# A change to a kernel

A Trainium2 kernel in raw Bass. Each change is traced through the code before it is run; then its result is given, and at the end why.

## The inputs

From the reference program:

~~~python
kernel_name = 'mk_adaln_ffn_d2_seqx_r8_1f5007'
~~~

The reference program's inputs, by name, type and shape:

~~~text
x: float32 [64, 32, 512]
cond_128: float32 [64, 128]
fside_S_0: float32 [32]
L0_cond_weight: float32 [32, 8, 9]
L0_cond_c_weight: float32 [32, 128]
L0_ffn_weight: float32 [512, 512]
L1_cond_W0: float32 [128, 128]
L1_cond_b0: float32 [128]
L1_cond_W1: float32 [128, 128]
L1_cond_b1: float32 [128]
L1_cond_W2: float32 [128, 8]
L1_cond_b2: float32 [8]
L1_cond_weight: float32 [8, 32, 32, 1]
L1_cond_bias_k: float32 [8, 32]
L1_ffn_kernel: bool [512, 512]
L1_ffn_scale: float32 []
~~~

## The kernel

This version passes the check below. Parts that the changes do not touch are left out, as marked.

~~~python
from contextlib import ExitStack
import concourse.bass as bass
from concourse import mybir
P = 128
F32 = mybir.dt.float32
F32R = mybir.dt.float32r
F16 = mybir.dt.float16
U8 = mybir.dt.uint8
ALU = mybir.AluOpType
ACT = mybir.ActivationFunctionType
AX_X = mybir.AxisListType.X
QMAX = 127.0
HALF_BIAS = 1536.0
ROUND = 1.5 * 2.0 ** 23 + 0x6600
TINY = 1.2e-38
def adaln_ffn(nc, x, cond, fside, conv_w, cond_w, ffn0_w, w0, b0, w1, b1, w2, b2, mix_w, mix_b,
              ffn1_w, ffn1_scale, out):
    B, C, L = x.shape
    D = cond.shape[1]
    _, CG, TAPS = conv_w.shape
    G = C // CG
    NK = w2.shape[1]
    NB = P // C
    NT = B // NB
    LC = L // P
    PAD = TAPS // 2
    SH = 2
    MS = (TAPS + 1) // SH
    CH = C // 2
    GH = G // 2
    NR = P // (CH * SH)
    HL = L // SH
    XW = L + 2 * PAD
    OL = P // C
    OH = C // OL
    NQ = B * C // 512
    NX = 2
    NX1 = 6
    NH = 3
    WARM = (7, 3)
    assert D == P and CH * SH == C and NR == 4 and MS * SH == TAPS + 1 and NT == 16 and NQ == 4
    x_rows = x.rearrange("b c l -> (b c) l")
    out_rows = out.rearrange("b c l -> (b c) l")
    with ExitStack() as ctx:
        def sb(name, shape, dt=F32):
            return ctx.enter_context(nc.sbuf_tensor(name, shape, dt))
        def sem(name):
            return ctx.enter_context(nc.semaphore(name))
        ident = sb("ident", [P, P])
        ident_h = sb("ident_h", [P, P], F16)
        ones = sb("ones", [P, P])
        ones_r = sb("ones_r", [2, P], F32R)
        half_col = sb("half_col", [P, 1])
        table_col = sb("table_col", [P, 2])
        group_mask = sb("group_mask", [C, G])
        fold = sb("fold", [C, CH])
        row_mask = sb("row_mask", [P, 2 * NR])
        low_high = sb("low_high", [P, 2])
        ident_p = sb("ident_p", [P, P], F16)
        conv_pad = sb("conv_pad", [C, CG, TAPS + 3])
        conv_spread = sb("conv_spread", [C, SH, MS, G, CG, SH])
        conv_st = sb("conv_st", [P, MS, CH, SH])
        fside_row = sb("fside_row", [1, C])
        fside_rep = sb("fside_rep", [1, C, SH])
        bias_col = sb("bias_col", [P, 2, NT])
        cond_raw = sb("cond_raw", [B, D])
        cond_w_raw = sb("cond_w_raw", [C, D])
# ... lines 68 to 78 left out
        w0_sb = sb("w0_sb", [D, P])
        w1_sb = sb("w1_sb", [P, P])
# ... lines 81 to 93 left out
        mix = sb("mix", [P, NT, P])
        xs = sb("xs", [P, NX, 2, NB, XW])
        ysb = sb("ysb", [P, 4, 2, HL])
        row_max = sb("row_max", [P, 2, 2, 2])
        row_swap = sb("row_swap", [P, 2, 2, 2])
        row_both = sb("row_both", [P, 2, 2, 2])
        c_scale = sb("c_scale", [P, 2, 2, 2])
        c_inv = sb("c_inv", [P, 2, 2, 2])
        n_scale = sb("n_scale", [P, 2, 2, 2])
        n_high = sb("n_high", [P, 2, 2])
        a_scale = sb("a_scale", [P, NT])
        rounded = sb("rounded", [P, 4, 2, HL])
        xq = sb("xq", [P, 2, 4 * P], F16)
# ... lines 107 to 113 left out
        ps = ctx.enter_context(nc.psum_tensor("ps", [P, 8, 512], F32))
        Y = [ps[:, r, :] for r in range(NR)]
        TURN, ACC, Z, FIN = ps[:, 4, :], ps[:, 5, :], ps[:, 6, :], ps[:, 7, :]
        SMALL = Z
        QTURN = [ACC, TURN]
        warm_set = sem("warm_set"); pads_set = sem("pads_set"); consts_set = sem("consts_set")
# ... lines 120 to 126 left out
        w0_in = sem("w0_in"); b0_in = sem("b0_in"); w1_in = sem("w1_in"); b1_in = sem("b1_in")
# ... lines 128 to 138 left out
        wq_ready = sem("wq_ready"); wsc_mm = sem("wsc_mm"); wsc_ready = sem("wsc_ready")
        x_in = [[sem(f"x_in{s}{q}") for q in range(2)] for s in range(NX)]
        xr_in = [sem(f"xr_in{s}") for s in range(4)]
        stored = [sem(f"stored{s}") for s in range(4)]
        conv_done = sem("conv_done"); y_ready = sem("y_ready"); max_done = sem("max_done")
        swap_done = sem("swap_done"); both_done = sem("both_done"); cscale_done = sem("cscale_done")
        cinv_done = sem("cinv_done"); nscale_done = sem("nscale_done"); nhigh_done = sem("nhigh_done")
        ascale_done = sem("ascale_done"); quant_done = sem("quant_done"); turn_done = sem("turn_done")
        xq_ready = sem("xq_ready"); ffn0_done = sem("ffn0_done"); delta_ready = sem("delta_ready")
        x1_ready = sem("x1_ready"); mix_done = sem("mix_done"); z_ready = sem("z_ready")
        hi_ready = sem("hi_ready"); lo_ready = sem("lo_ready"); ffn1_done = sem("ffn1_done")
        res_ready = sem("res_ready")
        def need(eng, s, value):
            if value > 0:
                eng.wait_ge(s, value)
        def slot(t):
            return t // 4 % NX
        def mix_block(b, ol):
            return mix[C * b:C * (b + 1), :, C * b + ol:C * (b + 1):OL]
        def agg_block(b, ol):
            return FIN[C * ol:C * (ol + 1), :].rearrange("p (o t b) -> p b t o", o=OH, b=NB)[:, b]
        block = ctx.enter_context(nc.Block())
# ... lines 161 to 203 left out
        def _(pe):
            def warm(n):
                for _ in range(n):
                    pe.matmul(ACC[:, 0:P], ones[:], ones[:], start=True, stop=True)
            def hidden1():
                pe.wait_ge(w0_in, 16)
                pe.matmul(SMALL[:, 0:B], w0_sb[:], cond_T[:, 0:B], start=True, stop=True).then_inc(h_mm, 1)
            def hidden2():
                pe.wait_ge(h_ready, 1)
                pe.wait_ge(w1_in, 16)
                pe.matmul(SMALL[:, B:2 * B], w1_sb[:], hid[:, 0, :], start=True, stop=True).then_inc(h_mm, 1)
            def logits():
                pe.wait_ge(h_ready, 2)
                pe.wait_ge(w2_in, 16)
                pe.matmul(SMALL[0:B, 2 * B:2 * B + NK], hid[:, 1, :], w2_sb[:], start=True, stop=True)\
                  .then_inc(logits_mm, 1)
            def ffn0_weights(a):
                pe.wait_ge(q_rounded, a + 1)
                need(pe, wq_ready, a - 1)
                for ih in range(2):
                    for p in range(2):
                        first = 4 * P * ih + 2 * p
                        mm = pe.transpose(QTURN[a % 2].bitcast(F16)[:, P * (2 * ih + p):P * (2 * ih + p + 1)],
                                          q_round[:, a, :].bitcast(F16)[:, first:first + 4 * P - 3:4], ident_h[:])
                mm.then_inc(q_turned, 1)
            def ffn0_scales():
                pe.wait_ge(wq_ready, LC)
                for a in range(LC):
                    mm = pe.matmul(TURN[:, P * a:P * (a + 1)], q_max[:, 1, a:a + 1].to_broadcast([P, P]), ident[:],
                                   start=True, stop=True)
                mm.then_inc(wsc_mm, 1)
            def attention():
                pe.wait_ge(att_ready, 1)
                pe.transpose(SMALL[0:NK, 3 * B:4 * B], att[:, 2, :], ident[0:B, 0:B]).then_inc(att_turned, 1)
            def mixing_weights():
                pe.wait_ge(att_copied, 1)
                pe.wait_ge(mixk_in, 16)
                pe.wait_ge(mixb_in, 16)
                pe.matmul(SMALL[0:B, 4 * B:4 * B + C], att_T[:], mixb[:], start=True, stop=True).then_inc(aggb_mm, 1)
                for h in range(OH):
                    mm = pe.matmul(FIN[:, B * h:B * (h + 1)],
                                   mixk[:, OL * h:OL * (h + 1), :].rearrange("k o c -> k (o c)"), att_T[:],
                                   start=True, stop=True)
                mm.then_inc(agg_mm, 1)
            def spread_bias(n, last_turn):
                pe.wait_ge(aggb_rows, 32)
                pe.wait_ge(consts_set, 2)
                need(pe, xq_ready, last_turn + 1)
                pe.matmul(TURN, ones_r[:], aggb_row[:, 512 * n:512 * (n + 1)], start=True, stop=True).then_inc(bc_mm, 1)
            def conv_inputs(n, qs):
                for q in qs:
                    pe.wait_ge(x_in[n % NX][q], 64 * (n // NX + 1))
                need(pe, y_ready, 2 * (4 * n + 2 * qs[0]))
            def conv_step(n, qs, m):
                for r in range(NR):
                    for j in range(NB):
                        mm = pe.matmul(Y[r][C * j:C * (j + 1), HL * qs[0]:HL * (qs[-1] + 1)],
                                       conv_st[C * r:C * (r + 1), m].rearrange("k o p -> k (o p)"),
                                       xs[C * r:C * (r + 1), n % NX, qs[0]:qs[-1] + 1, j, SH * m:SH * m + L - 1:SH],
                                       start=(m == 0), stop=(m == MS - 1), tile_position=(C * r, C * j))
                return mm
# ... lines 265 to 269 left out
            def turn_tile(t):
                pe.wait_ge(quant_done, t + 1)
                need(pe, xq_ready, t)
                if t in (4, 5, 6):
                    pe.wait_ge(bc_copied, t - 2)
                for g in range(2):
                    for ih in range(2):
                        first = 2 * P * ih
                        turned = TURN[:, 2 * P * ih:2 * P * (ih + 1)].rearrange("i (p j g o) -> i g p j o", p=SH, j=NB, g=2)
                        mm = pe.matmul(turned[:, g], rounded[:, t % 4, g, :].bitcast(F16)[:, first:first + 2 * P:2],
                                       ident_p[:], start=True, stop=True)
                mm.then_inc(turn_done, 1)
            def ffn0_tile(t):
                pe.wait_ge(xq_ready, t + 1)
                need(pe, delta_ready, t)
                for c in range(LC):
                    mm = pe.matmul(ACC, xq[:, t % 2, P * c:P * (c + 1)], wq[:, c, :], start=(c == 0), stop=(c == LC - 1))
                mm.then_inc(ffn0_done, 1)
# ... lines 288 to 294 left out
            def ffn1_tile(t):
# ... lines 296 to 300 left out
                for c in range(LC):
                    mm = pe.matmul(FIN, z_lo[:, t % NH, P * c:P * (c + 1)], sign[:, c, :], start=False,
                                   stop=(c == LC - 1))
                mm.then_inc(ffn1_done, 1)
            pe.wait_ge(warm_set, 1)
            warm(WARM[0])
            pe.wait_ge(fold_ready, 1)
            pe.wait_ge(spread_ready, SH * SH)
            for p in range(SH):
                for m in range(MS):
                    for h in range(2):
                        at = CH * (MS * p + m)
                        mm = pe.matmul(FIN[64 * h:64 * (h + 1), at:at + CH],
                                       conv_spread[:, p, m].rearrange("o g c s -> o (g c s)"), fold[:],
                                       start=True, stop=True, tile_position=(0, 64 * h))
            mm.then_inc(conv_turned, 1)
            pe.wait_ge(ident_ready, 1)
            pe.wait_ge(cond_in, 16)
            pe.wait_ge(cond_w_in, 16)
            pe.transpose(TURN[:, 0:B], cond_raw[:], ident[0:B, 0:B])
            pe.transpose(TURN[:, B:B + C], cond_w_raw[:], ident[0:C, 0:C]).then_inc(cond_turned, 1)
            warm(WARM[1])
            pe.wait_ge(cond_copied, 2)
            hidden1()
            pe.wait_ge(fside_copied, 1)
            for g in range(2):
                for j in range(NB):
                    pe.matmul(FIN[C * j:C * (j + 1), 256 + NT * g:256 + NT * (g + 1)],
                              cond_wT[:, CH * g:CH * (g + 1)].rearrange("d o p -> d (o p)"),
                              cond_T[:, j:B:NB], start=True, stop=False, tile_position=(0, C * j))
                for j in range(NB):
                    mm = pe.matmul(FIN[C * j:C * (j + 1), 256 + NT * g:256 + NT * (g + 1)],
                                   fside_rep[:, CH * g:CH * (g + 1)].rearrange("a o p -> a (o p)"),
                                   ones[0:1, 0:NT], start=False, stop=True, tile_position=(0, C * j))
            mm.then_inc(ctx_ready, 1)
            hidden2()
            conv_inputs(0, [0])
            pe.wait_ge(conv_copied, 1)
            for m in range(MS):
                mm = conv_step(0, [0], m)
                if m == 1:
                    logits()
            mm.then_inc(conv_done, 1)
            attention()
            pe.wait_ge(ident_h_ready, 2)
            ffn0_weights(0)
            ffn0_weights(1)
            pe.wait_ge(bias_copied, 1)
            mixing_weights()
            ffn0_weights(2)
            ffn0_weights(3)
            conv(0, [1])
            ffn0_scales()
            pe.wait_ge(wsc_ready, 1)
            turn_tile(0)
            ffn0_tile(0)
            turn_tile(1)
            spread_bias(0, 1)
            ffn0_tile(1)
            pe.wait_ge(agg_copied, 2)
            mix_tile(0)
            pe.wait_ge(bc_copied, 1)
            pe.wait_ge(sign_ready, 1)
            for t in range(4, NT + 5):
                if t % 2 == 0 and t < NT:
# ... lines 366 to 377 left out
        def _(dve):
            dve.memset(conv_pad[:], 0.0).then_inc(pad_zeroed, 1)
            dve.memset(xs[:].rearrange("p n q b w -> p (n q b) w")[:, :, 0:PAD], 0.0).then_inc(pads_set, 1)
            dve.memset(xs[:].rearrange("p n q b w -> p (n q b) w")[:, :, PAD + L - 1:XW], 0.0).then_inc(pads_set, 1)
            dve.memset(ones[:], 1.0).then_inc(warm_set, 1)
            dve.memset(ones_r[:].bitcast(F32), 1.0).then_inc(consts_set, 1)
            dve.memset(half_col[:], -HALF_BIAS).then_inc(consts_set, 1)
            def conv_weights():
                dve.wait_ge(ident_ready, 1)
                dve.tensor_tensor(fold[:], ident[0:C, 0:CH], ident[0:C, CH:C], ALU.add).then_inc(fold_ready, 1)
                dve.wait_ge(mask_ready, 1)
                dve.wait_ge(conv_in, 16)
# ... lines 390 to 395 left out
                           .then_inc(spread_ready, 1)
            def conv_copy():
                dve.wait_ge(conv_turned, 1)
                dve.tensor_copy(conv_st[:], FIN[:, 0:SH * MS * CH].rearrange("k (p m o) -> k m o p", p=SH, m=MS))\
                   .then_inc(conv_copied, 1)
            def conv_bias():
                dve.wait_ge(ctx_ready, 1)
                dve.tensor_copy(bias_col[:], FIN[:, 256:256 + 2 * NT].rearrange("r (g t) -> r g t", g=2)).then_inc(bias_copied, 1)
            def ffn0_maximum(a):
                dve.wait_ge(q_in[a], 16)
                dve.tensor_reduce(q_max[:, 0, a:a + 1], q_raw[:, a, :], AX_X, ALU.max, apply_absolute_value=True)\
                   .then_inc(q_maxima, 1)
            def ffn0_inverses(h):
                a = slice(2 * h, 2 * h + 2)
                dve.wait_ge(q_maxima, 2 * h + 2)
                dve.tensor_scalar(q_max[:, 2, a], q_max[:, 0, a], 1.0 / QMAX, TINY, ALU.mult, ALU.max).then_inc(q_floored, 1)
                dve.tensor_scalar(q_max[:, 1, a], q_max[:, 0, a], 1.0 / QMAX, None, ALU.mult).then_inc(q_scales, 1)
                dve.wait_ge(q_floored, h + 1)
                dve.reciprocal(q_inv[:, a], q_max[:, 2, a]).then_inc(q_inverted, 1)
            def ffn0_scales():
                dve.wait_ge(wsc_mm, 1)
                dve.tensor_copy(w_scale[:], TURN).then_inc(wsc_ready, 1)
            def softmax_first():
                dve.wait_ge(logits_mm, 1)
                dve.wait_ge(b2_in, 16)
                dve.tensor_tensor(att[:, 0, :], SMALL[0:B, 2 * B:2 * B + NK], b2_rows[:], ALU.add).then_inc(soft_step, 1)
                dve.wait_ge(soft_step, 1)
                dve.tensor_reduce(att_s[:, 0:1], att[:, 0, :], AX_X, ALU.max).then_inc(soft_step, 1)
                dve.wait_ge(soft_step, 2)
                dve.tensor_scalar(att_s[:, 1:2], att_s[:, 0:1], -1.0, None, ALU.mult).then_inc(soft_step, 1)
            def softmax_second():
                dve.wait_ge(exp_ready, 1)
                dve.reciprocal(att_s[:, 3:4], att_s[:, 2:3]).then_inc(soft_step, 1)
                dve.wait_ge(soft_step, 4)
                dve.tensor_scalar(att[:, 2, :], att[:, 1, :], att_s[:, 3:4], None, ALU.mult).then_inc(att_ready, 1)
            def attention_copy():
                dve.wait_ge(att_turned, 1)
                dve.tensor_copy(att_T[:], SMALL[0:NK, 3 * B:4 * B]).then_inc(att_copied, 1)
# ... lines 434 to 439 left out
            def mixing_weights():
                dve.wait_ge(mix_zeroed, 1)
                dve.wait_ge(agg_mm, 1)
                for b in range(NB):
                    last = dve.tensor_copy(mix_block(b, OL - 1), agg_block(b, OL - 1))
                last.then_inc(agg_copied, 1)
            def maxima(t):
                q, h = t // 2 % 2, t % 2
                dve.wait_ge(y_ready, 2 * t + 2)
                need(dve, quant_done, t - 3)
                dve.tensor_reduce(row_max[:, q, h, :], ysb[:, t % 4], AX_X, ALU.max, apply_absolute_value=True)\
                   .then_inc(max_done, 1)
            def scales(t, n):
                q, hs = t // 2 % 2, slice(t % 2, t % 2 + n)
                flat = lambda a: a[:, q, hs, :].rearrange("r h g -> r (h g)")
                done = t + n
                dve.wait_ge(max_done, done)
                dve.stream_shuffle(flat(row_swap), flat(row_max), [i ^ 1 for i in range(32)]).then_inc(swap_done, n)
                dve.wait_ge(swap_done, done)
                dve.scalar_tensor_tensor(out=flat(row_both), in0=flat(row_max), scalar=QMAX * TINY, in1=flat(row_swap),
                                         op0=ALU.max, op1=ALU.max).then_inc(both_done, n)
                dve.wait_ge(both_done, done)
                dve.tensor_scalar(flat(c_scale), flat(row_both), 1.0 / QMAX, None, ALU.mult).then_inc(cscale_done, n)
                dve.wait_ge(cscale_done, done)
                dve.reciprocal(flat(c_inv), flat(c_scale)).then_inc(cinv_done, n)
                dve.stream_shuffle(flat(n_scale), flat(c_scale), [2 * (i % 16) for i in range(32)]).then_inc(nscale_done, n)
                dve.wait_ge(nscale_done, done)
                dve.tensor_scalar(n_high[:, q, hs], n_scale[:, q, hs, 1], low_high[:, 1:2], None, ALU.mult)\
                   .then_inc(nhigh_done, n)
                dve.wait_ge(nhigh_done, done)
                dve.scalar_tensor_tensor(out=a_scale[:, t:t + n], in0=n_scale[:, q, hs, 0], scalar=low_high[:, 0:1],
                                         in1=n_high[:, q, hs], op0=ALU.mult, op1=ALU.add).then_inc(ascale_done, n)
            def dequantise(t):
                dve.wait_ge(ffn0_done, t + 1)
                dve.wait_ge(ascale_done, t + 1)
                need(dve, x1_ready, t - 1)
                dve.scalar_tensor_tensor(out=delta[:, t % 2, :], in0=ACC, scalar=a_scale[:, t:t + 1],
                                         in1=w_scale[:], op0=ALU.mult, op1=ALU.mult).then_inc(delta_ready, 1)
            def mix_bias(t):
                dve.wait_ge(mix_done, t + 1)
# ... lines 480 to 485 left out
            def result(t):
                dve.wait_ge(ffn1_done, t + 1)
                need(dve, stored[t % 4], 16 * (t // 4))
                dve.scalar_tensor_tensor(out=res[:, t % 4, :], in0=FIN, scalar=scale_col[:, 0:1],
                                         in1=x1[:, t % NX1, :], op0=ALU.mult, op1=ALU.add).then_inc(res_ready, 1)
            conv_weights()
            conv_copy()
            dve.wait_ge(cond_turned, 1)
            dve.tensor_copy(cond_T[:], TURN[:, 0:B]).then_inc(cond_copied, 1)
            dve.tensor_copy(cond_wT[:], TURN[:, B:B + C].unsqueeze(2).to_broadcast([D, C, SH])).then_inc(cond_copied, 1)
            dve.wait_ge(fside_in, 16)
            dve.tensor_copy(fside_rep[:], fside_row[:].unsqueeze(2).to_broadcast([1, C, SH])).then_inc(fside_copied, 1)
            conv_bias()
            ffn0_maximum(0)
            ffn0_maximum(1)
            ffn0_inverses(0)
            softmax_first()
            ffn0_maximum(2)
            softmax_second()
            ffn0_maximum(3)
            ffn0_inverses(1)
            attention_copy()
            dve.wait_ge(rowm_ready, 1)
            dve.tensor_reduce(low_high[:], row_mask[:].rearrange("r (k h) -> r h k", h=2), AX_X, ALU.add)\
               .then_inc(low_high_ready, 1)
            dve.wait_ge(low_high_ready, 1)
            maxima(0)
            maxima(1)
            scales(0, 2)
            mixed_bias()
            mixing_weights()
            ffn0_scales()
            maxima(2)
            maxima(3)
            scales(2, 2)
            dequantise(0)
            dequantise(1)
            dve.wait_ge(scale_in, 16)
            for t in range(4, NT + 5):
                if 0 <= t - 4 < NT:
                    mix_bias(t - 4)
                if t % 2 == 0 and t < NT:
                    maxima(t)
                if t % 2 == 1 and t < NT:
                    scales(t - 1, 2)
                if t - 5 >= 0:
                    result(t - 5)
                if t % 2 == 0 and t < NT:
# ... lines 534 to 536 left out
        @block.scalar
        def _(act):
            act.dma_start(cond_raw[:], cond).then_inc(cond_in, 16)
            act.dma_start(cond_w_raw[:], cond_w).then_inc(cond_w_in, 16)
            act.dma_start(w0_sb[:], w0).then_inc(w0_in, 16)
            act.dma_start(b0_col[:], b0.rearrange("(c a) -> c a", a=1)).then_inc(b0_in, 16)
            act.dma_start(w1_sb[:], w1).then_inc(w1_in, 16)
            act.dma_start(b1_col[:], b1.rearrange("(c a) -> c a", a=1)).then_inc(b1_in, 16)
            act.wait_ge(consts_set, 2)
            act.activation(table_col[:, 0:1], half_col[:], ACT.Gelu).then_inc(gelu_table, 1)
            def hidden(n, bias_in, bias):
                act.wait_ge(h_mm, n + 1)
                act.wait_ge(bias_in, 16)
                act.activation(hid[:, n, :], SMALL[:, B * n:B * (n + 1)], ACT.Gelu, bias=bias).then_inc(h_ready, 1)
            def ffn0_weights(a):
                act.wait_ge(q_turned, a + 1)
                act.activation(wq[:, :, P * a:P * (a + 1)],
                               QTURN[a % 2].bitcast(F16)[:, 0:L].rearrange("p (c f) -> p c f", c=LC),
                               ACT.Identity, bias=half_col[:, 0:1]).then_inc(wq_ready, 1)
# ... lines 556 to 559 left out
            def mixing_weights():
                act.wait_ge(mix_zeroed, 1)
                act.wait_ge(agg_mm, 1)
                for ol in range(OL - 1):
                    for b in range(NB):
                        last = act.activation(mix_block(b, ol), agg_block(b, ol), ACT.Copy)
                last.then_inc(agg_copied, 1)
            def spread_bias(n):
                act.wait_ge(bc_mm, n + 1)
                act.activation(aggb_bc[:, 4 * n:4 * (n + 1), :].rearrange("p t r -> p (t r)"), TURN, ACT.Copy)\
                   .then_inc(bc_copied, 1)
            def convolved(t, g):
                act.wait_ge(conv_done, t // 2 + 1)
                act.wait_ge(bias_copied, 1)
                need(act, quant_done, t - 3)
                act.activation(ysb[:, t % 4, g, :], Y[2 * (t % 2) + g][:, HL * (t // 2 % 2):HL * (t // 2 % 2 + 1)],
                               ACT.Identity, bias=bias_col[:, g, t:t + 1]).then_inc(y_ready, 1)
            def quantised(t):
                act.wait_ge(turn_done, t + 1)
                need(act, ffn0_done, t - 1)
                act.activation(xq[:, t % 2, :], TURN, ACT.Identity, bias=half_col[:, 0:1])\
                   .then_inc(xq_ready, 1)
            def high_part(t):
                act.wait_ge(z_ready, t + 1)
                need(act, ffn1_done, t - NH + 1)
                act.activation(z_hi[:, t % NH, :], z[:, t % 2, :], ACT.Copy).then_inc(hi_ready, 1)
            hidden(0, b0_in, b0_col[:, 0:1])
            hidden(1, b1_in, b1_col[:, 0:1])
            exponentials()
            convolved(0, 0)
# ... lines 590 to 593 left out
            ffn0_weights(1)
            ffn0_weights(2)
            ffn0_weights(3)
            mixing_weights()
            act.wait_ge(aggb_lo, 1)
            for h in range(2):
                act.dma_start(aggb_row[h:h + 1, :].bitcast(F32).rearrange("a (b o) -> a b o", b=B),
                              aggb[:, h, :].bitcast(F32)).then_inc(aggb_rows, 16)
            convolved(2, 0)
            convolved(2, 1)
            quantised(0)
            convolved(3, 0)
            convolved(3, 1)
            quantised(1)
# ... lines 608 to 623 left out
                    convolved(t + 1, 1)
        @block.gpsimd
        def _(pool):
            nc.gpsimd.memset(ident[:], 0.0).then_inc(ident_part, 1)
            pool.wait_ge(ident_part, 1)
            nc.gpsimd.affine_select(out=ident[:], in_=ident[:], compare_op=ALU.not_equal, fill=1.0, base=0,
                                    pattern=[[-1, P]], channel_multiplier=1).then_inc(ident_ready, 1)
            nc.gpsimd.memset(group_mask[:], 1.0).then_inc(mask_part, 1)
            pool.wait_ge(mask_part, 1)
            nc.gpsimd.affine_select(out=group_mask[:], in_=group_mask[:], compare_op=ALU.is_ge, fill=0.0, base=0,
                                    pattern=[[-CG, G]], channel_multiplier=1).then_inc(mask_part, 1)
            pool.wait_ge(mask_part, 2)
            nc.gpsimd.affine_select(out=group_mask[:], in_=group_mask[:], compare_op=ALU.is_ge, fill=0.0,
                                    base=CG - 1, pattern=[[CG, G]], channel_multiplier=-1).then_inc(mask_ready, 1)
            pool.dma_start(fside_row[:], fside.rearrange("(a c) -> a c", a=1)).then_inc(fside_in, 16)
            pool.dma_start(w2_sb[:], w2).then_inc(w2_in, 16)
            pool.dma_start(b2_rows[:], b2.partition_broadcast(B)).then_inc(b2_in, 16)
            pool.dma_start(mixk[:], mix_w).then_inc(mixk_in, 16)
            pool.dma_start(mixb[:], mix_b).then_inc(mixb_in, 16)
            pool.wait_ge(ident_ready, 1)
            nc.gpsimd.tensor_copy(ident_h[:], ident[:]).then_inc(ident_h_ready, 1)
            nc.gpsimd.tensor_copy(ident_p[:].rearrange("k (p o) -> k p o", p=SH), ident[:].rearrange("k (o p) -> k p o", p=SH))\
              .then_inc(ident_h_ready, 1)
# ... lines 647 to 651 left out
            nc.gpsimd.affine_select(out=row_mask[:], in_=row_mask[:], compare_op=ALU.is_ge, fill=0.0,
                                    base=CH - 1, pattern=[[CH, 2 * NR]], channel_multiplier=-1).then_inc(rowm_ready, 1)
            nc.gpsimd.memset(mix[:], 0.0).then_inc(mix_zeroed, 1)
            for a in range(LC):
                pool.wait_ge(q_inverted, a // 2 + 1)
                nc.gpsimd.tensor_scalar(q_round[:, a, :], q_raw[:, a, :], q_inv[:, a:a + 1], ROUND, ALU.mult, ALU.add)\
                  .then_inc(q_rounded, 1)
            def quantise(t):
                q, h = t // 2 % 2, t % 2
                pool.wait_ge(cinv_done, t + 1)
                pool.wait_ge(y_ready, 2 * t + 2)
                need(pool, turn_done, t - 3)
                for g in range(2):
                    last = nc.gpsimd.tensor_scalar(rounded[:, t % 4, g, :], ysb[:, t % 4, g, :], c_inv[:, q, h, g:g + 1], ROUND,
                                                   ALU.mult, ALU.add)
                last.then_inc(quant_done, 1)
            def first_sum(t):
                pool.wait_ge(delta_ready, t + 1)
                pool.wait_ge(xr_in[t % 4], 16 * (t // 4 + 1))
                need(pool, res_ready, t - NX1 + 1)
                nc.gpsimd.tensor_tensor(x1[:, t % NX1, :], xr[:, t % 4, :], delta[:, t % 2, :], ALU.add)\
                  .then_inc(x1_ready, 1)
            def low_part(t):
                pool.wait_ge(hi_ready, t + 1)
                need(pool, ffn1_done, t - NH + 1)
                nc.gpsimd.tensor_tensor(z_lo[:, t % NH, :], z[:, t % 2, :], z_hi[:, t % NH, :].bitcast(F32), ALU.subtract)\
                  .then_inc(lo_ready, 1)
            quantise(0)
            quantise(1)
            pool.wait_ge(sign_in, 16)
            nc.gpsimd.tensor_scalar(sign[:], sign_raw[:], 2.0, -1.0, ALU.mult, ALU.add).then_inc(sign_ready, 1)
            quantise(2)
            quantise(3)
            first_sum(0)
            first_sum(1)
            for t in range(4, NT + 5):
                if 0 <= t - 4 < NT:
                    low_part(t - 4)
                if t % 2 == 1 and t < NT:
                    quantise(t - 1)
                    quantise(t)
                if 2 <= t - 2 < NT:
                    first_sum(t - 2)
_INS = ['x', 'cond_128', 'fside_S_0', 'L0_cond_weight', 'L0_cond_c_weight', 'L0_ffn_weight', 'L1_cond_W0',
        'L1_cond_b0', 'L1_cond_W1', 'L1_cond_b1', 'L1_cond_W2', 'L1_cond_b2', 'L1_cond_weight',
        'L1_cond_bias_k', 'L1_ffn_kernel', 'L1_ffn_scale']
def kernel(**inputs):
# ... lines 699 to 704 left out
    for name in _INS:
# ... lines 706 to 711 left out
        args.append(nc.dram_tensor(f"in_{name}_dram", a.shape, _mybir.dt.from_np(a.dtype), kind="ExternalInput").ap())
    out = nc.dram_tensor("out_0_dram", arrays["in_x_dram"].shape, _mybir.dt.float32, kind="ExternalOutput").ap()
# ... lines 714 to 717 left out
~~~

## The check

Each version is built for the chip and then run in the instruction-level simulator with its race detector on. The run must end, and the outputs must be finite and agree with the reference within bounds. A version can fail by a data race, a semaphore race, a deadlock, NaN or inf, wrong values, a read of memory that it has not written, or a refusal by the build. The simulator fills memory that was never written with NaN and refuses most reads of bytes that still belong to an earlier tile.

## Change 1, to the kernel above

~~~diff
--- before.py
+++ after.py
@@ -37,7 +37,6 @@
     NX = 2
     NX1 = 6
     NH = 3
-    WARM = (7, 3)
     assert D == P and CH * SH == C and NR == 4 and MS * SH == TAPS + 1 and NT == 16 and NQ == 4
     x_rows = x.rearrange("b c l -> (b c) l")
     out_rows = out.rearrange("b c l -> (b c) l")
@@ -50,6 +49,7 @@
         ident_h = sb("ident_h", [P, P], F16)
         ones = sb("ones", [P, P])
         ones_r = sb("ones_r", [2, P], F32R)
+        ones_h = sb("ones_h", [P, 512], F16)
         half_col = sb("half_col", [P, 1])
         table_col = sb("table_col", [P, 2])
         group_mask = sb("group_mask", [C, G])
@@ -61,7 +61,7 @@
         conv_spread = sb("conv_spread", [C, SH, MS, G, CG, SH])
         conv_st = sb("conv_st", [P, MS, CH, SH])
         fside_row = sb("fside_row", [1, C])
-        fside_rep = sb("fside_rep", [1, C, SH])
+        fside_rep = sb("fside_rep", [1, 2, NB, CH, SH])
         bias_col = sb("bias_col", [P, 2, NT])
         cond_raw = sb("cond_raw", [B, D])
         cond_w_raw = sb("cond_w_raw", [C, D])
@@ -94,13 +94,13 @@
         mix = sb("mix", [P, NT, P])
         xs = sb("xs", [P, NX, 2, NB, XW])
         ysb = sb("ysb", [P, 4, 2, HL])
-        row_max = sb("row_max", [P, 2, 2, 2])
-        row_swap = sb("row_swap", [P, 2, 2, 2])
-        row_both = sb("row_both", [P, 2, 2, 2])
-        c_scale = sb("c_scale", [P, 2, 2, 2])
-        c_inv = sb("c_inv", [P, 2, 2, 2])
-        n_scale = sb("n_scale", [P, 2, 2, 2])
-        n_high = sb("n_high", [P, 2, 2])
+        row_max = sb("row_max", [P, 3, 8])
+        row_both = sb("row_both", [P, 8])
+        c_one = sb("c_one", [P, 8])
+        c_inv = sb("c_inv", [P, 8])
+        n_both = sb("n_both", [P, 8])
+        n_scale = sb("n_scale", [P, 8])
+        n_high = sb("n_high", [P, 4])
         a_scale = sb("a_scale", [P, NT])
         rounded = sb("rounded", [P, 4, 2, HL])
         xq = sb("xq", [P, 2, 4 * P], F16)
@@ -141,8 +141,9 @@
         xr_in = [sem(f"xr_in{s}") for s in range(4)]
         stored = [sem(f"stored{s}") for s in range(4)]
         conv_done = sem("conv_done"); y_ready = sem("y_ready"); max_done = sem("max_done")
-        swap_done = sem("swap_done"); both_done = sem("both_done"); cscale_done = sem("cscale_done")
-        cinv_done = sem("cinv_done"); nscale_done = sem("nscale_done"); nhigh_done = sem("nhigh_done")
+        swap_done = sem("swap_done"); both_done = sem("both_done"); cone_done = sem("cone_done")
+        cinv_done = sem("cinv_done"); nboth_done = sem("nboth_done"); nscale_done = sem("nscale_done")
+        nhigh_done = sem("nhigh_done"); floor_set = sem("floor_set")
         ascale_done = sem("ascale_done"); quant_done = sem("quant_done"); turn_done = sem("turn_done")
         xq_ready = sem("xq_ready"); ffn0_done = sem("ffn0_done"); delta_ready = sem("delta_ready")
         x1_ready = sem("x1_ready"); mix_done = sem("mix_done"); z_ready = sem("z_ready")
@@ -153,6 +154,10 @@
                 eng.wait_ge(s, value)
         def slot(t):
             return t // 4 % NX
+        def conv_turns():
+            return FIN[0:2 * C, 0:SH * MS * CH].rearrange("k (p m o) -> k m o p", p=SH, m=MS)
+        def four(t, n=2):
+            return slice(2 * (t % 4), 2 * (t % 4 + n))
         def mix_block(b, ol):
             return mix[C * b:C * (b + 1), :, C * b + ol:C * (b + 1):OL]
         def agg_block(b, ol):
@@ -204,7 +209,7 @@
         def _(pe):
             def warm(n):
                 for _ in range(n):
-                    pe.matmul(ACC[:, 0:P], ones[:], ones[:], start=True, stop=True)
+                    pe.matmul(ACC, ones_h[:, 0:P], ones_h[:], start=True, stop=True)
             def hidden1():
                 pe.wait_ge(w0_in, 16)
                 pe.matmul(SMALL[:, 0:B], w0_sb[:], cond_T[:, 0:B], start=True, stop=True).then_inc(h_mm, 1)
@@ -247,7 +252,7 @@
                 mm.then_inc(agg_mm, 1)
             def spread_bias(n, last_turn):
                 pe.wait_ge(aggb_rows, 32)
-                pe.wait_ge(consts_set, 2)
+                pe.wait_ge(consts_set, 3)
                 need(pe, xq_ready, last_turn + 1)
                 pe.matmul(TURN, ones_r[:], aggb_row[:, 512 * n:512 * (n + 1)], start=True, stop=True).then_inc(bc_mm, 1)
             def conv_inputs(n, qs):
@@ -303,63 +308,67 @@
                                    stop=(c == LC - 1))
                 mm.then_inc(ffn1_done, 1)
             pe.wait_ge(warm_set, 1)
-            warm(WARM[0])
+            warm(9)
             pe.wait_ge(fold_ready, 1)
             pe.wait_ge(spread_ready, SH * SH)
             for p in range(SH):
                 for m in range(MS):
-                    for h in range(2):
-                        at = CH * (MS * p + m)
-                        mm = pe.matmul(FIN[64 * h:64 * (h + 1), at:at + CH],
-                                       conv_spread[:, p, m].rearrange("o g c s -> o (g c s)"), fold[:],
-                                       start=True, stop=True, tile_position=(0, 64 * h))
+                    at = CH * (MS * p + m)
+                    mm = pe.matmul(FIN[0:2 * C, at:at + CH], conv_spread[:, p, m].rearrange("o g c s -> o (g c s)"),
+                                   fold[:], start=True, stop=True)
             mm.then_inc(conv_turned, 1)
             pe.wait_ge(ident_ready, 1)
             pe.wait_ge(cond_in, 16)
             pe.wait_ge(cond_w_in, 16)
             pe.transpose(TURN[:, 0:B], cond_raw[:], ident[0:B, 0:B])
             pe.transpose(TURN[:, B:B + C], cond_w_raw[:], ident[0:C, 0:C]).then_inc(cond_turned, 1)
-            warm(WARM[1])
+            warm(3)
             pe.wait_ge(cond_copied, 2)
             hidden1()
+            pe.wait_ge(conv_copied, 2)
             pe.wait_ge(fside_copied, 1)
             for g in range(2):
                 for j in range(NB):
-                    pe.matmul(FIN[C * j:C * (j + 1), 256 + NT * g:256 + NT * (g + 1)],
+                    pe.matmul(FIN[C * j:C * (j + 1), NT * g:NT * (g + 1)],
                               cond_wT[:, CH * g:CH * (g + 1)].rearrange("d o p -> d (o p)"),
                               cond_T[:, j:B:NB], start=True, stop=False, tile_position=(0, C * j))
-                for j in range(NB):
-                    mm = pe.matmul(FIN[C * j:C * (j + 1), 256 + NT * g:256 + NT * (g + 1)],
-                                   fside_rep[:, CH * g:CH * (g + 1)].rearrange("a o p -> a (o p)"),
-                                   ones[0:1, 0:NT], start=False, stop=True, tile_position=(0, C * j))
+                mm = pe.matmul(FIN[:, NT * g:NT * (g + 1)], fside_rep[:, g].rearrange("a j o p -> a (j o p)"),
+                               ones[0:1, 0:NT], start=False, stop=True)
             mm.then_inc(ctx_ready, 1)
+            warm(2)
             hidden2()
+            warm(4)
+            logits()
+            warm(4)
             conv_inputs(0, [0])
-            pe.wait_ge(conv_copied, 1)
             for m in range(MS):
                 mm = conv_step(0, [0], m)
-                if m == 1:
-                    logits()
+                if m == 2:
+                    attention()
             mm.then_inc(conv_done, 1)
-            attention()
+            pe.wait_ge(bias_copied, 1)
+            mixing_weights()
             pe.wait_ge(ident_h_ready, 2)
             ffn0_weights(0)
             ffn0_weights(1)
-            pe.wait_ge(bias_copied, 1)
-            mixing_weights()
             ffn0_weights(2)
             ffn0_weights(3)
-            conv(0, [1])
             ffn0_scales()
-            pe.wait_ge(wsc_ready, 1)
-            turn_tile(0)
+            warm(6)
+            conv_inputs(0, [1])
+            for m in range(MS):
+                if m == 3:
+                    pe.wait_ge(wsc_ready, 1)
+                    turn_tile(0)
+                mm = conv_step(0, [1], m)
+            mm.then_inc(conv_done, 1)
             ffn0_tile(0)
             turn_tile(1)
             spread_bias(0, 1)
             ffn0_tile(1)
             pe.wait_ge(agg_copied, 2)
+            pe.wait_ge(bc_copied, 1)
             mix_tile(0)
-            pe.wait_ge(bc_copied, 1)
             pe.wait_ge(sign_ready, 1)
             for t in range(4, NT + 5):
                 if t % 2 == 0 and t < NT:
@@ -379,9 +388,11 @@
             dve.memset(conv_pad[:], 0.0).then_inc(pad_zeroed, 1)
             dve.memset(xs[:].rearrange("p n q b w -> p (n q b) w")[:, :, 0:PAD], 0.0).then_inc(pads_set, 1)
             dve.memset(xs[:].rearrange("p n q b w -> p (n q b) w")[:, :, PAD + L - 1:XW], 0.0).then_inc(pads_set, 1)
-            dve.memset(ones[:], 1.0).then_inc(warm_set, 1)
+            dve.memset(ones_h[:], 1.0).then_inc(warm_set, 1)
+            dve.memset(half_col[:], -HALF_BIAS).then_inc(consts_set, 1)
             dve.memset(ones_r[:].bitcast(F32), 1.0).then_inc(consts_set, 1)
-            dve.memset(half_col[:], -HALF_BIAS).then_inc(consts_set, 1)
+            dve.memset(ones[:], 1.0).then_inc(consts_set, 1)
+            dve.memset(row_max[:, 2, :], QMAX * TINY).then_inc(floor_set, 1)
             def conv_weights():
                 dve.wait_ge(ident_ready, 1)
                 dve.tensor_tensor(fold[:], ident[0:C, 0:CH], ident[0:C, CH:C], ALU.add).then_inc(fold_ready, 1)
@@ -396,11 +407,10 @@
                            .then_inc(spread_ready, 1)
             def conv_copy():
                 dve.wait_ge(conv_turned, 1)
-                dve.tensor_copy(conv_st[:], FIN[:, 0:SH * MS * CH].rearrange("k (p m o) -> k m o p", p=SH, m=MS))\
-                   .then_inc(conv_copied, 1)
+                dve.tensor_copy(conv_st[0:2 * C], conv_turns()).then_inc(conv_copied, 1)
             def conv_bias():
                 dve.wait_ge(ctx_ready, 1)
-                dve.tensor_copy(bias_col[:], FIN[:, 256:256 + 2 * NT].rearrange("r (g t) -> r g t", g=2)).then_inc(bias_copied, 1)
+                dve.tensor_copy(bias_col[:], FIN[:, 0:2 * NT].rearrange("r (g t) -> r g t", g=2)).then_inc(bias_copied, 1)
             def ffn0_maximum(a):
                 dve.wait_ge(q_in[a], 16)
                 dve.tensor_reduce(q_max[:, 0, a:a + 1], q_raw[:, a, :], AX_X, ALU.max, apply_absolute_value=True)\
@@ -440,35 +450,29 @@
             def mixing_weights():
                 dve.wait_ge(mix_zeroed, 1)
                 dve.wait_ge(agg_mm, 1)
-                for b in range(NB):
-                    last = dve.tensor_copy(mix_block(b, OL - 1), agg_block(b, OL - 1))
+                for ol in range(OL // 2, OL):
+                    for b in range(NB):
+                        last = dve.tensor_copy(mix_block(b, ol), agg_block(b, ol))
                 last.then_inc(agg_copied, 1)
             def maxima(t):
-                q, h = t // 2 % 2, t % 2
                 dve.wait_ge(y_ready, 2 * t + 2)
-                need(dve, quant_done, t - 3)
-                dve.tensor_reduce(row_max[:, q, h, :], ysb[:, t % 4], AX_X, ALU.max, apply_absolute_value=True)\
+                need(dve, both_done, t - 3)
+                dve.tensor_reduce(row_max[:, 0, four(t, 1)], ysb[:, t % 4], AX_X, ALU.max, apply_absolute_value=True)\
                    .then_inc(max_done, 1)
-            def scales(t, n):
-                q, hs = t // 2 % 2, slice(t % 2, t % 2 + n)
-                flat = lambda a: a[:, q, hs, :].rearrange("r h g -> r (h g)")
-                done = t + n
+            def scales(t):
+                done = t + 2
                 dve.wait_ge(max_done, done)
-                dve.stream_shuffle(flat(row_swap), flat(row_max), [i ^ 1 for i in range(32)]).then_inc(swap_done, n)
+                dve.stream_shuffle(row_max[:, 1, four(t)], row_max[:, 0, four(t)], [i ^ 1 for i in range(32)])\
+                   .then_inc(swap_done, 2)
                 dve.wait_ge(swap_done, done)
-                dve.scalar_tensor_tensor(out=flat(row_both), in0=flat(row_max), scalar=QMAX * TINY, in1=flat(row_swap),
-                                         op0=ALU.max, op1=ALU.max).then_inc(both_done, n)
+                need(dve, cinv_done, t - 2)
+                need(dve, nscale_done, t - 2)
+                dve.tensor_reduce(row_both[:, four(t)], row_max[:, :, four(t)].rearrange("r k c -> r c k"), AX_X, ALU.max)\
+                   .then_inc(both_done, 2)
                 dve.wait_ge(both_done, done)
-                dve.tensor_scalar(flat(c_scale), flat(row_both), 1.0 / QMAX, None, ALU.mult).then_inc(cscale_done, n)
-                dve.wait_ge(cscale_done, done)
-                dve.reciprocal(flat(c_inv), flat(c_scale)).then_inc(cinv_done, n)
-                dve.stream_shuffle(flat(n_scale), flat(c_scale), [2 * (i % 16) for i in range(32)]).then_inc(nscale_done, n)
-                dve.wait_ge(nscale_done, done)
-                dve.tensor_scalar(n_high[:, q, hs], n_scale[:, q, hs, 1], low_high[:, 1:2], None, ALU.mult)\
-                   .then_inc(nhigh_done, n)
-                dve.wait_ge(nhigh_done, done)
-                dve.scalar_tensor_tensor(out=a_scale[:, t:t + n], in0=n_scale[:, q, hs, 0], scalar=low_high[:, 0:1],
-                                         in1=n_high[:, q, hs], op0=ALU.mult, op1=ALU.add).then_inc(ascale_done, n)
+                dve.reciprocal(c_one[:, four(t)], row_both[:, four(t)]).then_inc(cone_done, 2)
+                dve.stream_shuffle(n_both[:, four(t)], row_both[:, four(t)], [2 * (i % 16) for i in range(32)])\
+                   .then_inc(nboth_done, 2)
             def dequantise(t):
                 dve.wait_ge(ffn0_done, t + 1)
                 dve.wait_ge(ascale_done, t + 1)
@@ -489,35 +493,37 @@
                 dve.scalar_tensor_tensor(out=res[:, t % 4, :], in0=FIN, scalar=scale_col[:, 0:1],
                                          in1=x1[:, t % NX1, :], op0=ALU.mult, op1=ALU.add).then_inc(res_ready, 1)
             conv_weights()
-            conv_copy()
             dve.wait_ge(cond_turned, 1)
             dve.tensor_copy(cond_T[:], TURN[:, 0:B]).then_inc(cond_copied, 1)
             dve.tensor_copy(cond_wT[:], TURN[:, B:B + C].unsqueeze(2).to_broadcast([D, C, SH])).then_inc(cond_copied, 1)
+            conv_copy()
             dve.wait_ge(fside_in, 16)
-            dve.tensor_copy(fside_rep[:], fside_row[:].unsqueeze(2).to_broadcast([1, C, SH])).then_inc(fside_copied, 1)
+            for g in range(2):
+                last = dve.tensor_copy(fside_rep[:, g], fside_row[:, CH * g:CH * (g + 1)].unsqueeze(1).unsqueeze(3)
+                                       .to_broadcast([1, NB, CH, SH]))
+            last.then_inc(fside_copied, 1)
             conv_bias()
+            dve.wait_ge(rowm_ready, 1)
+            dve.tensor_reduce(low_high[:], row_mask[:].rearrange("r (k h) -> r h k", h=2), AX_X, ALU.add)\
+               .then_inc(low_high_ready, 1)
+            softmax_first()
+            softmax_second()
             ffn0_maximum(0)
             ffn0_maximum(1)
             ffn0_inverses(0)
-            softmax_first()
+            attention_copy()
             ffn0_maximum(2)
-            softmax_second()
             ffn0_maximum(3)
             ffn0_inverses(1)
-            attention_copy()
-            dve.wait_ge(rowm_ready, 1)
-            dve.tensor_reduce(low_high[:], row_mask[:].rearrange("r (k h) -> r h k", h=2), AX_X, ALU.add)\
-               .then_inc(low_high_ready, 1)
-            dve.wait_ge(low_high_ready, 1)
             maxima(0)
             maxima(1)
-            scales(0, 2)
+            scales(0)
             mixed_bias()
             mixing_weights()
             ffn0_scales()
             maxima(2)
             maxima(3)
-            scales(2, 2)
+            scales(2)
             dequantise(0)
             dequantise(1)
             dve.wait_ge(scale_in, 16)
@@ -527,7 +533,7 @@
                 if t % 2 == 0 and t < NT:
                     maxima(t)
                 if t % 2 == 1 and t < NT:
-                    scales(t - 1, 2)
+                    scales(t - 1)
                 if t - 5 >= 0:
                     result(t - 5)
                 if t % 2 == 0 and t < NT:
@@ -537,13 +543,16 @@
         @block.scalar
         def _(act):
             act.dma_start(cond_raw[:], cond).then_inc(cond_in, 16)
+            act.dma_start(w0_sb[:], w0).then_inc(w0_in, 16)
             act.dma_start(cond_w_raw[:], cond_w).then_inc(cond_w_in, 16)
-            act.dma_start(w0_sb[:], w0).then_inc(w0_in, 16)
             act.dma_start(b0_col[:], b0.rearrange("(c a) -> c a", a=1)).then_inc(b0_in, 16)
-            act.dma_start(w1_sb[:], w1).then_inc(w1_in, 16)
             act.dma_start(b1_col[:], b1.rearrange("(c a) -> c a", a=1)).then_inc(b1_in, 16)
-            act.wait_ge(consts_set, 2)
+            act.dma_start(fside_row[:], fside.rearrange("(a c) -> a c", a=1)).then_inc(fside_in, 16)
+            act.wait_ge(consts_set, 3)
             act.activation(table_col[:, 0:1], half_col[:], ACT.Gelu).then_inc(gelu_table, 1)
+            def conv_copy():
+                act.wait_ge(conv_copied, 1)
+                act.activation(conv_st[2 * C:4 * C], conv_turns(), ACT.Copy).then_inc(conv_copied, 1)
             def hidden(n, bias_in, bias):
                 act.wait_ge(h_mm, n + 1)
                 act.wait_ge(bias_in, 16)
@@ -560,7 +569,7 @@
             def mixing_weights():
                 act.wait_ge(mix_zeroed, 1)
                 act.wait_ge(agg_mm, 1)
-                for ol in range(OL - 1):
+                for ol in range(OL // 2):
                     for b in range(NB):
                         last = act.activation(mix_block(b, ol), agg_block(b, ol), ACT.Copy)
                 last.then_inc(agg_copied, 1)
@@ -583,6 +592,7 @@
                 act.wait_ge(z_ready, t + 1)
                 need(act, ffn1_done, t - NH + 1)
                 act.activation(z_hi[:, t % NH, :], z[:, t % 2, :], ACT.Copy).then_inc(hi_ready, 1)
+            conv_copy()
             hidden(0, b0_in, b0_col[:, 0:1])
             hidden(1, b1_in, b1_col[:, 0:1])
             exponentials()
@@ -594,14 +604,14 @@
             ffn0_weights(1)
             ffn0_weights(2)
             ffn0_weights(3)
-            mixing_weights()
             act.wait_ge(aggb_lo, 1)
             for h in range(2):
                 act.dma_start(aggb_row[h:h + 1, :].bitcast(F32).rearrange("a (b o) -> a b o", b=B),
                               aggb[:, h, :].bitcast(F32)).then_inc(aggb_rows, 16)
+            mixing_weights()
+            quantised(0)
             convolved(2, 0)
             convolved(2, 1)
-            quantised(0)
             convolved(3, 0)
             convolved(3, 1)
             quantised(1)
@@ -624,6 +634,7 @@
                     convolved(t + 1, 1)
         @block.gpsimd
         def _(pool):
+            pool.dma_start(w1_sb[:], w1).then_inc(w1_in, 16)
             nc.gpsimd.memset(ident[:], 0.0).then_inc(ident_part, 1)
             pool.wait_ge(ident_part, 1)
             nc.gpsimd.affine_select(out=ident[:], in_=ident[:], compare_op=ALU.not_equal, fill=1.0, base=0,
@@ -635,7 +646,6 @@
             pool.wait_ge(mask_part, 2)
             nc.gpsimd.affine_select(out=group_mask[:], in_=group_mask[:], compare_op=ALU.is_ge, fill=0.0,
                                     base=CG - 1, pattern=[[CG, G]], channel_multiplier=-1).then_inc(mask_ready, 1)
-            pool.dma_start(fside_row[:], fside.rearrange("(a c) -> a c", a=1)).then_inc(fside_in, 16)
             pool.dma_start(w2_sb[:], w2).then_inc(w2_in, 16)
             pool.dma_start(b2_rows[:], b2.partition_broadcast(B)).then_inc(b2_in, 16)
             pool.dma_start(mixk[:], mix_w).then_inc(mixk_in, 16)
@@ -656,14 +666,30 @@
                 pool.wait_ge(q_inverted, a // 2 + 1)
                 nc.gpsimd.tensor_scalar(q_round[:, a, :], q_raw[:, a, :], q_inv[:, a:a + 1], ROUND, ALU.mult, ALU.add)\
                   .then_inc(q_rounded, 1)
+            def inverses(t):
+                pool.wait_ge(cone_done, t + 2)
+                need(pool, quant_done, t - 2)
+                nc.gpsimd.tensor_scalar(c_inv[:, four(t)], c_one[:, four(t)], QMAX, None, ALU.mult).then_inc(cinv_done, 2)
+            def row_scales(t):
+                pool.wait_ge(nboth_done, t + 2)
+                nc.gpsimd.tensor_scalar(n_scale[:, four(t)], n_both[:, four(t)], 1.0 / QMAX, None, ALU.mult)\
+                  .then_inc(nscale_done, 2)
+                pool.wait_ge(nscale_done, t + 2)
+                by_half = n_scale[:, four(t)].rearrange("r (h g) -> r h g", g=2)
+                nc.gpsimd.tensor_scalar(n_high[:, t % 4:t % 4 + 2], by_half[:, :, 1], low_high[:, 1:2], None, ALU.mult)\
+                  .then_inc(nhigh_done, 2)
+                pool.wait_ge(nhigh_done, t + 2)
+                for h in range(2):
+                    last = nc.gpsimd.tensor_scalar(a_scale[:, t + h:t + h + 1], by_half[:, h, 0:1], low_high[:, 0:1],
+                                                   n_high[:, t % 4 + h:t % 4 + h + 1], ALU.mult, ALU.add)
+                last.then_inc(ascale_done, 2)
             def quantise(t):
-                q, h = t // 2 % 2, t % 2
                 pool.wait_ge(cinv_done, t + 1)
                 pool.wait_ge(y_ready, 2 * t + 2)
                 need(pool, turn_done, t - 3)
                 for g in range(2):
-                    last = nc.gpsimd.tensor_scalar(rounded[:, t % 4, g, :], ysb[:, t % 4, g, :], c_inv[:, q, h, g:g + 1], ROUND,
-                                                   ALU.mult, ALU.add)
+                    last = nc.gpsimd.tensor_scalar(rounded[:, t % 4, g, :], ysb[:, t % 4, g, :],
+                                                   c_inv[:, 2 * (t % 4) + g:2 * (t % 4) + g + 1], ROUND, ALU.mult, ALU.add)
                 last.then_inc(quant_done, 1)
             def first_sum(t):
                 pool.wait_ge(delta_ready, t + 1)
@@ -676,20 +702,27 @@
                 need(pool, ffn1_done, t - NH + 1)
                 nc.gpsimd.tensor_tensor(z_lo[:, t % NH, :], z[:, t % 2, :], z_hi[:, t % NH, :].bitcast(F32), ALU.subtract)\
                   .then_inc(lo_ready, 1)
+            pool.wait_ge(low_high_ready, 1)
+            inverses(0)
             quantise(0)
             quantise(1)
+            row_scales(0)
             pool.wait_ge(sign_in, 16)
             nc.gpsimd.tensor_scalar(sign[:], sign_raw[:], 2.0, -1.0, ALU.mult, ALU.add).then_inc(sign_ready, 1)
+            inverses(2)
             quantise(2)
             quantise(3)
+            row_scales(2)
             first_sum(0)
             first_sum(1)
             for t in range(4, NT + 5):
                 if 0 <= t - 4 < NT:
                     low_part(t - 4)
                 if t % 2 == 1 and t < NT:
+                    inverses(t - 1)
                     quantise(t - 1)
                     quantise(t)
+                    row_scales(t - 1)
                 if 2 <= t - 2 < NT:
                     first_sum(t - 2)
 _INS = ['x', 'cond_128', 'fside_S_0', 'L0_cond_weight', 'L0_cond_c_weight', 'L0_ffn_weight', 'L1_cond_W0',
~~~

### Trace

1. Hunks in order.
- `WARM` removed; `ones_h` [P,512] F16 added; `fside_rep` becomes [1,2,NB,CH,SH].
- Scale buffers reshaped: `row_max` [P,3,8], `row_both`, `c_one`, `c_inv`, `n_both`, `n_scale` [P,8], `n_high` [P,4].
- New semaphores `cone_done`, `nboth_done`, `floor_set`; helpers `conv_turns`, `four`.
- `warm` fills all of ACC from `ones_h`; `spread_bias` waits `consts_set` 3.
- PE prologue: conv turn on FIN[0:64], wait `conv_copied` 2, context bias in FIN columns 0:32 with one closing matmul, more `warm`, steps reordered.
- DVE memsets: `ones` now increments `consts_set`; `row_max[:, 2, :]` increments `floor_set`.
- DVE `conv_copy`, `conv_bias`, `mixing_weights`, `maxima`, `scales` rewritten; main order changed.
- ACT: DMAs moved, wait `consts_set` 3, new `conv_copy`, `mixing_weights` cut to `range(OL // 2)`, order changed.
- Pool: `w1` DMA, `inverses`, `row_scales`, new `c_inv` index, wait `low_high_ready`.

2. Constants. `CH * SH == C` and NR = 4 give C = 32, CH = 16, NB = 4, OL = 4, OH = 8; NT = 16 gives B = 64. `turn_tile` reads 2·2P halves of a row of HL floats, so HL = 256, L = 512, LC = 4. `four(0)` = 0:4, `four(2)` = 4:8, `four(4)` = 0:4, `four(14)` = 4:8; `four(3,1)` = 6:8. All lie inside 8 columns. SBUF growth is about 1.5 KiB.

3. Is the floor row ordered before its read? Writer: `dve.memset(row_max[:, 2, :], QMAX * TINY).then_inc(floor_set, 1)`. Reader: the `tensor_reduce` over `row_max[:, :, four(t)]` in `scales(0)`. No `wait_ge(floor_set, ...)` appears in the diff. The Trainium skill, "VectorE: DVE Perf Modes", states that a same-engine read-after-write without a semaphore can read stale data, and that one intervening op removes it on the chip. Here `scales(0)` waits `max_done` 2 and `swap_done` 2, raised at completion of later DVE instructions on a strict FIFO queue, with many instructions between. A completed later instruction covers the memset, so this stays a minor doubt.

4. Is `ones` set before PE reads `ones[0:1, 0:NT]`? PE no longer gets it from `warm_set`. ACT does `wait_ge(consts_set, 3)`, then `conv_copy` increments `conv_copied`, and PE waits `conv_copied` 2. That chain closes it. The three `consts_set` increments all come from DVE and both waiters ask for 3.

5. `conv_copied`: DVE raises it to 1, ACT waits 1 and raises it to 2, PE waits 2. Each value has one source. The two reads of FIN[0:64] are serialised by it, and PE overwrites FIN columns 0:32 only afterwards. ACT reads PSUM partitions 0:64 and writes SBUF 64:128; whether the builder accepts that partition shift, the Trainium skill does not say.

6. Context bias, written-bits. For g = 0, four `start=True` matmuls, one per quadrant j, write columns 0:16; the closing matmul with 128 columns of `fside_rep[:, g]` adds onto set bits. For g = 1 the bits clear again, but g = 0 is finished and its data stays. `fside_rep[:, g]` flattens to (j o p) = 4·16·2 = 128, matching the partitions. Values hold.

7. Bank 5 (ACC = QTURN[0]) and the new `warm(6)`. `ffn0_weights(2)` waits `wq_ready` 1 before rewriting ACC; `ffn0_scales` waits `wq_ready` 4, so ACT has read both turns before `warm(6)`. TURN: `turn_tile(0)` follows `wait_ge(wsc_ready, 1)`. Closed.

8. Bank 6 (SMALL). `attention()` waits `att_ready`, after DVE's read of the logits. PE `mixing_weights` waits `att_copied`. ACT's `hidden(1)` read precedes `h_ready` 2. `mixed_bias` and `exponentials` are partly left out.

9. Deadlock? ACT order: `ffn0_weights(1..3)`, wait `aggb_lo`, `mixing_weights`, `quantised(0)`, `convolved(2, ·)`. PE: `turn_tile(0)` inside conv(0,[1]) needs `wsc_ready` (DVE `ffn0_scales`, after `scales(0)`, `mixed_bias`, `mixing_weights`, which need `y_ready` 4 and `agg_mm`) and `quant_done` 1 (Pool, after `cone_done` 2). `attention()` at m = 2 needs DVE softmax, which needs only `logits_mm` and `exp_ready`; `rowm_ready` comes from Pool before the `q_inverted` waits. DVE `scales(2)` needs `cinv_done` 0; `scales(4)` needs 2 and `nscale_done` 2, from Pool's prologue. `dequantise(0)` needs `ascale_done` 1 from `row_scales(0)`. No cycle in the printed lines; ACT lines 590 to 593 are left out.

10. Reuse of scale columns, t = 4 (columns 0:4). `maxima(4)` waits `both_done` 1, met by the +2 of `scales(0)`. `c_one`, `n_both`: DVE waits `cinv_done` 2 and `nscale_done` 2, so Pool has read them. `c_inv`: `inverses(4)` waits `quant_done` 2. `n_scale` and `n_high` in `row_scales(4)` are overwritten with no wait on `ascale_done`; `nboth_done` 6 follows `y_ready` chains. At t = 14 the same offsets hold with 12. Arithmetic: `c_inv` = 127/max, `n_scale` = max/127, as before up to rounding.

11. Bank 7 (FIN) and `mixing_weights`. PE: `mm.then_inc(agg_mm, 1)`. DVE: `wait_ge(mix_zeroed, 1)`, `wait_ge(agg_mm, 1)`. ACT: the same two waits. Neither waits on `agg_copied`. `agg_block(b, ol)` is `FIN[C * ol:C * (ol + 1), :]`, quadrant ol. Before: ACT ol 0,1,2, DVE ol 3. After: ACT ol 0,1, DVE ol 2,3. The Trainium skill, "PSUM — Partial Sum Buffer", says two engines collide per bank × quadrant and different quadrants run clean. Quadrants stay disjoint, and `mix_block` columns `ol::OL` are disjoint. All 4·4 blocks are covered; PE waits `agg_copied` 2.

12. Does any PE write enter FIN or TURN early? `mixing_weights` follows `bias_copied` 1. `turn_tile(1)` waits `xq_ready` 1, `spread_bias(0, 1)` waits `xq_ready` 2. `mix_tile(0)` now also follows `bc_copied` 1, from ACT lines left out; ACT's `spread_bias(0)` needs `bc_mm` 1, issued earlier on PE.

13. Y banks. `turn_tile(0)` sits between conv steps but writes bank 4, leaving the open groups in banks 0 to 3 intact. `conv_inputs(0, [1])` waits `y_ready` 4, so ACT has read Y[0..3]. ACT `quantised(0)` reads bank 4 while PE continues in 0 to 3. `ffn0_tile(0)` starts ACC with `start=(c == 0)`.

14. Removed waits. `dve.wait_ge(low_high_ready, 1)` moves to Pool, now the only reader of `low_high`. `need(dve, quant_done, t - 3)` guarded `c_inv`, which step 10 covers. `pe.wait_ge(conv_copied, 1)` is replaced by the wait for 2. `fside_copied` rides on the second of two DVE copies, in order. Operands: Pool's `tensor_scalar` forms use SBUF fp32 pointer scalars only; `warm` writes 512 fp32 columns, one bank.

15. Weighing. No printed line gives a certain fault. The riskiest new access is the read of `row_max[:, 2, :]`, whose own semaphore `floor_set` is never waited on; `dve.wait_ge(swap_done, done)` on a later DVE instruction closes it. Next come Pool's unguarded rewrite of `n_scale` and ACT's partition-shifted copy. Should one fail, a data race is likeliest. The forecast is a pass.

Verdict before the run: it passes the check (chance of passing: 57 in 100).

### Result

The version passed the check. It also gave the right result on a Trainium2 chip.

## Why change 1 passed

A near version failed with a data race:

~~~text
PsumBankConflict: PSUM bank conflict (core 0): Activation READ(ps) and the earlier PE WRITE(ps) both use PSUM bank 5, partitions 0-31, and nothing orders them: the earlier instruction is PE instruction #147 and engine Activation is only synchronized with PE instructions through #141.
Prior Instruction I-336 :  PE Matmult out=[dt.float32@ps_set+2560:[[4096, 128], [1, 512]]] in=[dt.float16@ones_h_set:[[512, 128], [1, 512]], dt.float16@ones_h_set:[[512, 128], [1, 128]]] start_tensor_calc=True stop_tensor_calc=True tile_size=(128, 128) tile_position=(0, 0) 
[cut]
~~~

From that version to this one:

~~~diff
--- before.py
+++ after.py
@@ -352,8 +352,6 @@
             ffn0_weights(0)
             ffn0_weights(1)
-            warm(2)
             ffn0_weights(2)
             ffn0_weights(3)
-            warm(2)
             ffn0_scales()
             warm(6)
~~~

The weak point is PSUM bank 5. `warm` now writes all of `ACC`, and `QTURN = [ACC, TURN]` puts the transposes of `ffn0_weights(0)` and `ffn0_weights(2)` there for ScalarE to read. The deciding rule is from the Trainium skill, "PSUM — Partial Sum Buffer": two engines must not use one bank × quadrant at once, so a semaphore has to order them.

The five early `warm` calls precede the transpose that raises `q_turned`, which ScalarE awaits. Rewriting `ACC` for a = 2 waits on `need(pe, wq_ready, a - 1)`, value 1. `warm(6)` follows `pe.wait_ge(wq_ready, LC)` in `ffn0_scales`, value 4, when all four reads are complete.

The near version placed a `warm(2)` ahead of each of these two waits. Its message names I-336, a matmul from `ones_h` to `ps_set+2560` (5 · 512, bank 5), as PE instruction #147, with ScalarE synchronized only through #141. The gap of six fits four transposes into `TURN` plus two warm matmuls. Both `warm(2)` calls fit that gap; the first, against the read for a = 0, is likely the pair.

On a chip the near version could also overwrite weights not yet read (not run).

The trace in hindsight. Step 7 decided it: it found the `wq_ready` 1 and `wq_ready` 4 waits that guard bank 5. Step 15 then ranked `row_max[:, 2, :]` as riskiest and omitted bank 5, where the near version broke.

Step 2 is false in "about 1.5 KiB": growth is 1024 + 768 + 64 = 1856 bytes per partition.

The pass settles that the build takes ScalarE's partition-shifted copy (step 5), and that the race detector accepts the unwaited `floor_set` (step 3) and the `n_scale` rewrite (step 10). The chip run gave right values with all three.

Steps 8, 9 and 12 rested on left-out lines; step 10's "`y_ready` chains" was not traced. Step 15 is false in calling the `n_scale` rewrite unguarded: before `row_scales(4)`, Pool's `first_sum(0)` waits `delta_ready` 1, and `dequantise(0)` raises it only after waiting on `ascale_done`, which the last read in `row_scales(0)` raises. Step 9's "needs only `logits_mm` and `exp_ready`" omits the wait on `b2_in`, a load that closes no cycle.

To carry over. When warm-up matmuls are added or moved, find every other name for the PSUM bank they write, and check that each one follows the wait for every earlier cross-engine read of that bank and precedes the writes whose increment the next reader awaits.
